# A change to a kernel

A Trainium2 kernel in raw Bass. Each change is traced through the code before it is run; then its result is given, and at the end why.

## The inputs

From the reference program:

~~~python
kernel_name = 'mk_cond_seq_d1_seqx_r2_18eb6f'
_drawn_inputs = setup_inputs
def setup_inputs(seed: int=0):
    np.random.seed(seed)
    _w = jnp.asarray
    def _rec_inputs():
        import jax
        import jax.numpy as jnp
        _rk = jax.random.key(seed)
        x = -0.0003929 + 0.9999 * jax.random.normal(jax.random.fold_in(_rk, 1), (8, 512, 512), jnp.float32)
        _lenS = 512 - jax.random.randint(jax.random.fold_in(_rk, 7), (8,), 0, max(1, 512 // 4) + 1, jnp.int32)
        _lenS2 = 512 - jax.random.randint(jax.random.fold_in(_rk, 8), (8,), 0, max(1, 512 // 4) + 1, jnp.int32)
        cond_256 = -0.0209273 + 1.04763 * jax.random.normal(jax.random.fold_in(_rk, 11), (8, 128), jnp.float32)
        return (x, cond_256)
    x, cond_256 = _rec_inputs()
    def _L0_cond_setup():
        import jax, jax.numpy as jnp
        import numpy as np
        EPS = 1e-06
        def act_quant(x):
            scale = 127.0 / jnp.clip(jnp.max(jnp.abs(x), axis=-1, keepdims=True), 1e-05, None)
            return jnp.clip(jnp.round(x * scale), -128.0, 127.0) / scale
        def weight_quant(w):
            scale = 1.0 / jnp.clip(jnp.mean(jnp.abs(w)), 1e-05, None)
            return jnp.clip(jnp.round(w * scale), -1.0, 1.0) / scale
        key = jax.random.key(seed)
        k0, k1, k2, k3, k4 = jax.random.split(key, 5)
        B, S, D, FF, C = (4, 2048, 512, 2048, 128)
        return {'x': jax.random.normal(k0, (B, S, D), jnp.float32), 'cond': jax.random.normal(k1, (B, C), jnp.float32), 'norm_w': jax.random.normal(k2, (D, C), jnp.float32) * 0.02, 'up_w': jax.random.normal(k3, (2 * FF, D), jnp.float32) * 0.02, 'down_w': jax.random.normal(k4, (D, FF), jnp.float32) * 0.02}
    _L0_cond_all = _L0_cond_setup()
    _L0_cond_in = {k: v for k, v in _L0_cond_all.items() if k in ('norm_w', 'up_w', 'down_w')}
    del _L0_cond_all
    return {'x': x, 'cond_256': cond_256, 'L0_cond_norm_w': _L0_cond_in['norm_w'], 'L0_cond_up_w': _L0_cond_in['up_w'], 'L0_cond_down_w': _L0_cond_in['down_w']}
def setup_inputs(seed=0):
    import zlib
    import numpy as np
    out = dict(_drawn_inputs(seed))
    spreads = {}
    factors = {}
    for name, (base, spread) in spreads.items():
        noise = np.random.default_rng([zlib.crc32(name.encode()), seed]).standard_normal(out[name].shape)
        drawn = base * np.exp(spread * noise) if base else spread * noise
        out[name] = jnp.asarray(drawn.astype(out[name].dtype))
    for name, factor in factors.items():
        out[name] = (out[name] * factor).astype(out[name].dtype)
    return out
~~~

## The kernel

This version passes the check below. Parts that the changes do not touch are left out, as marked.

~~~python
import concourse.bass as bass
from concourse import mybir
from contextlib import ExitStack
def gated_ffn_program(nc, x, cond, norm_w, up_w, down_w, out):
    F32, F16, I32 = mybir.dt.float32, mybir.dt.float16, mybir.dt.int32
    ALU, ACT, AX = mybir.AluOpType, mybir.ActivationFunctionType, mybir.AxisListType
    P = nc.NUM_PARTITIONS
    B, T, D = x.shape
    C = cond.shape[1]
    FF = down_w.shape[1]
    KT = D // P
    TT = T // P
    FT = FF // P
    VG = 2
    LAST = B - 1
    MAGIC = 1.5 * 2.0 ** 23
    EXPONENT = 0x7F800000
    TINY = 2.0 ** -100
    W_GAIN = 2.0 ** 13
    H_GAIN = 2.0 ** 9
    RMS_EPS = 1e-6
# ... lines 22 to 40 stand in the diff
    dw_v = down_w.rearrange("(k p) f -> k p f", p=P)
    ctx = ExitStack()
    with ctx:
# ... lines 44 to 47 left out
        def sem(name):
            return ctx.enter_context(nc.semaphore(name))
        wT = sb("wT", [P, FT, VG, 2 * KT * P], F16)
        dT = sb("dT", [P, FT, D], F16)
        h = sb("h", [P, (FT + EARLY) * T], F32)
        q = sb("q", [P, FT * T], F16)
        xT = sb("xT", [P, 2 * 2 * KT * T], F16)
        xin = sb("xin", [P, TT, D], F32)
        xres = sb("xres", [P, 2, D], F32)
        g = sb("g", [P, 2, T], F32)
        m = sb("m", [P, T], F32)
        mpart = sb("mpart", [P, T], F32)
        junk = sb("junk", [P, FF], F16)
        ident = sb("ident", [P, P], F32)
        ident16 = sb("ident16", [P, P], F16)
        ones = sb("ones", [P, P], F32)
        c_w = sb("c_w", [P, FT * VG], F32)
        inv_w = sb("inv_w", [P, FT * VG], F32)
        c_all = sb("c_all", [P, B * FT * VG], F32)
        c_b = sb("c_b", [P, B], F32)
        inv_b = sb("inv_b", [P, B], F32)
        scl = sb("scl", [P, KT * B], F32)
        bmax = sb("bmax", [P, B], F32)
        brow = sb("brow", [B, 1], F32)
        ss, ms, neg_half, r_pow, r_a, r_b, rstd, amax, amax_inv, qscale, dq = [
            sb(n, [P, TT], F32) for n in
            "ss ms neg_half r_pow r_a r_b rstd amax amax_inv qscale dq".split()]
        dwsum = sb("dwsum", [P, KT], F32)
        dwmean, sw, mdq = [sb(n, [P, 1], F32) for n in ("dwmean", "sw", "mdq")]
        wst = sb("wst", [P, WSTAGE, VG, D], F32)
        whl = sb("whl", [P, 2, VG, 2 * D], F16)
        ystage = whl[:, 0, :, :].rearrange("p v n -> p (v n)").bitcast(F32).rearrange("p (a d) -> p a d", a=2)
# ... lines 80 to 95 stand in the diff
            return scl[:, bass.ds(b + k * B, 1)]
        def x_block(ap, b):
            return ap[b] if isinstance(b, int) else ap[bass.ds(b, 1)].rearrange("o p t d -> p (o t) d")
        def x_tile(ap, b, t):
            return ap[b, :, t, :] if isinstance(b, int) else ap[bass.ds(b, 1), :, t, :].rearrange("o p d -> p (o d)")
        V = [pb("V0"), pb("V1")]
        G = [pb("G0"), pb("G1")]
        X = pb("X")
# ... lines 104 to 110 stand in the diff
        condT_psum = sem("condT_psum")
        condT_ready = sem("condT_ready")
        scl_psum = sem("scl_psum")
        scl_steps = sem("scl_steps")
# ... lines 115 to 120 stand in the diff
        pow_ready = sem("pow_ready")
        newton_steps = sem("newton_steps")
        rstd_ready = sem("rstd_ready")
        xn_ready = sem("xn_ready")
        xT_psum = sem("xT_psum")
        xhi_ready = sem("xhi_ready")
        xlo_ready = sem("xlo_ready")
# ... lines 128 to 134 left out
        c_ready = sem("c_ready")
        dw_loaded = [sem(f"dw_loaded{i}") for i in range(KT)]
        dw_sums = sem("dw_sums")
        dw_total_psum = sem("dw_total_psum")
        dw_steps = sem("dw_steps")
        dw_scale_ready = sem("dw_scale_ready")
        dw_scaled = sem("dw_scaled")
        dw_clipped = sem("dw_clipped")
        dw_rounded = sem("dw_rounded")
        dT_psum = sem("dT_psum")
        dT_ready = sem("dT_ready")
        gate_ready = sem("gate_ready")
        val_ready = sem("val_ready")
        gelu_done = sem("gelu_done")
        h_ready = sem("h_ready")
        max_ready = sem("max_ready")
        amaxT_psum = sem("amaxT_psum")
        amax_steps = sem("amax_steps")
        qscale_ready = sem("qscale_ready")
        dq_ready = sem("dq_ready")
        qscale_psum = sem("qscale_psum")
        q_scaled = sem("q_scaled")
        q_clipped = sem("q_clipped")
        q_ready = sem("q_ready")
        y_psum = sem("y_psum")
# ... lines 160 to 165 stand in the diff
            def load_w(p):
                if p >= WSTAGE:
                    sp.wait_ge(wlo_ready, VG * (p - WSTAGE + 1))
                sp.dma_start(wst[:, p % WSTAGE], up_v[p]).then_inc(w_loaded[p % WSTAGE], 16)
            def load_x(b):
# ... lines 171 to 188 stand in the diff
            load_x(1)
            for s in range(FT):
                if s + WSTAGE < FT:
                    load_w(s + WSTAGE)
                if s in DW_LOAD:
                    k = DW_LOAD[s]
                    sp.dma_start(dw[k], dw_v[k]).then_inc(dw_loaded[k], 16)
            sp.wait_ge(dT_psum, 2 * KT)
            with sp.Fori(1, LAST) as b:
# ... lines 198 to 207 stand in the diff
            pool.memset(ones[:, :], 1.0)
            pool.memset(neg_half[:, :], -0.5)
            pool.wait_ge(ident_steps, 1)
            pool.affine_select(out=ident[:, :], in_=ident[:, :], compare_op=ALU.not_equal, fill=1.0,
                               base=0, pattern=[[-1, P]], channel_multiplier=1).then_inc(ident_steps, 1)
            pool.wait_ge(ident_steps, 2)
            pool.tensor_copy(ident16[:, :], ident[:, :]).then_inc(consts_ready, 1)
            def rsqrt(b):
# ... lines 216 to 246 stand in the diff
                    act.wait_ge(wT_psum, VG * (p - 1))
                for v in (1, 0):
                    act.activation(whl[:, p % 2, v, 0:D], wst[:, p % WSTAGE, v, :], ACT.Copy,
                                   scale=inv_w[:, VG * p + v:VG * p + v + 1]).then_inc(whi_ready, 1)
            def w_out(p, v):
# ... lines 252 to 303 stand in the diff
                dve.wait_ge(squares_ready, b + 1)
                dve.tensor_scalar(ms[:, :], ss[:, :], 1.0 / D, RMS_EPS, ALU.mult, ALU.add).then_inc(ms_ready, 1)
            def refine(b):
                dve.wait_ge(pow_ready, b + 1)
                dve.tensor_tensor(r_a[:, :], r_pow[:, :], r_pow[:, :], ALU.mult).then_inc(newton_steps, 1)
                dve.wait_ge(newton_steps, 3 * b + 1)
                dve.tensor_tensor(r_b[:, :], r_a[:, :], ms[:, :], ALU.mult).then_inc(newton_steps, 1)
                dve.wait_ge(newton_steps, 3 * b + 2)
# ... lines 312 to 320 stand in the diff
                pair = slice(VG * p, VG * p + VG)
                dve.wait_ge(w_loaded[p % WSTAGE], 16 * (p // WSTAGE + 1))
                dve.tensor_reduce(inv_w[:, pair], wst[:, p % WSTAGE, :, :], AX.X, ALU.max,
                                  apply_absolute_value=True).then_inc(w_steps, 1)
                dve.wait_ge(w_steps, 3 * p + 1)
                dve.tensor_scalar(c_w[:, pair], inv_w[:, pair], TINY, 1.0 / W_GAIN, ALU.max, ALU.mult)\
                   .then_inc(w_steps, 1)
                dve.wait_ge(w_steps, 3 * p + 2)
                dve.tensor_scalar(c_w[:, pair].bitcast(I32), c_w[:, pair].bitcast(I32), EXPONENT, None,
                                  ALU.bitwise_and).then_inc(w_steps, 1)
                dve.wait_ge(w_steps, 3 * p + 3)
                dve.reciprocal(inv_w[:, pair], c_w[:, pair]).then_inc(w_scale_ready, 1)
            def w_low(p):
                for i, v in enumerate((1, 0)):
                    dve.wait_ge(whi_ready, VG * p + i + 1)
                    dve.scalar_tensor_tensor(out=whl[:, p % 2, v, D:2 * D], in0=wst[:, p % WSTAGE, v, :],
                                             scalar=inv_w[:, VG * p + v:VG * p + v + 1],
                                             in1=whl[:, p % 2, v, 0:D], op0=ALU.mult, op1=ALU.subtract)\
                       .then_inc(wlo_ready, 1)
# ... lines 340 to 410 stand in the diff
            dve.tensor_scalar(c_b[:, :].bitcast(I32), c_b[:, :].bitcast(I32), EXPONENT, None, ALU.bitwise_and)\
               .then_inc(scl_steps, 1)
            dve.wait_ge(scl_steps, 5)
            dve.reciprocal(inv_b[:, :], c_b[:, :]).then_inc(scl_steps, 1)
            dve.wait_ge(scl_steps, 6)
# ... lines 416 to 512 stand in the diff
                pe.wait_ge(wlo_ready, n + 1)
                if n >= 3:
                    pe.wait_ge(wT_ready, n - 2)
                bank = WB[n % 3][:, :].bitcast(F16)
                for j in range(2 * KT):
                    tr = pe.transpose(bank[:, j * P:(j + 1) * P], whl[:, p % 2, v, j * P:(j + 1) * P], ident16[:, :])
# ... lines 519 to 561 stand in the diff
                pe.transpose(G[0][:, k * P:(k + 1) * P], nw[:, k, :], ident[:, :])
            pe.transpose(V[0][:, 0:B], cnd, ident[0:B, 0:B]).then_inc(condT_psum, 1)
            pe.wait_ge(condT_ready, 1)
# ... lines 565 to 627 stand in the diff
    import numpy as _np
    import concourse.bacc as _bacc
    from concourse import mybir as _mybir
# ... lines 631 to 642 left out
    return r.results[0]["out_0_dram"]
~~~

## The check

Each version is built for the chip and then run in the instruction-level simulator with its race detector on. The run must end, and the outputs must be finite and agree with the reference within bounds. A version can fail by a data race, a semaphore race, a deadlock, NaN or inf, wrong values, a read of memory that it has not written, or a refusal by the build. The simulator fills memory that was never written with NaN and refuses most reads of bytes that still belong to an earlier tile.

## Change 1, to the kernel above

~~~diff
--- before.py
+++ after.py
@@ -22,19 +22,25 @@
     QMAX, QMIN, QEPS = 127.0, -128.0, 1e-5
     EARLY = 4
     PAIRS = FT // 2
-    QUANT_FROM = 1
+    QUANT_FROM = 0
     PAIR_ORDER = [(EARLY // 2 + i) % PAIRS for i in range(PAIRS)]
     XPREP_AT = {4 + k: k for k in range(KT)}
     DOWN_AFTER = {8: 0, 10: 1, 12: 2, 14: 3}
+    DOWN_AFTER_HALF = {8: 0, 11: 1}
     MAX_GROUPS = [(0, 4), (4, 4), (8, 4), (12, 3), (15, 1)]
     MAX_OPS = 2 * len(MAX_GROUPS) - 1
     MAX_AFTER = {s + n - 1: j for j, (s, n) in enumerate(MAX_GROUPS)}
     WSTAGE = 3
-    DW_LOAD = {3: 0, 4: 1, 5: 2, 6: 3}
-    DW_SUM = {6: 0, 7: 1, 8: 2, 9: 3}
-    DW_TOTAL = 10
-    DW_TERN = {11: 0, 12: 1, 13: 2, 14: 3}
-    DW_T = {12: 0, 13: 1, 14: 2, 15: 3}
+    SQUARES_0 = {0: (0, 1), 1: (2, 3)}
+    RMS_0, REFINE_0 = 2, 3
+    NORMALISE_0 = {4: (0, 1), 5: (2, 3)}
+    XPREP_AT_0 = {6 + k: k for k in range(KT)}
+    DW_LOAD = {k: k for k in range(KT)}
+    DW_SUM = {2 + k: k for k in range(KT)}
+    DW_TOTAL = 6
+    DW_SCALE = {7 + k: k for k in range(KT)}
+    DW_ROUND = {8 + k: k for k in range(KT)}
+    DW_T = {9 + k: k for k in range(KT)}
     x_v = x.rearrange("b (t p) d -> b p t d", p=P)
     out_v = out.rearrange("b (t p) d -> b p t d", p=P)
     up_v = up_w.rearrange("(v s p) d -> s p v d", v=VG, p=P)
@@ -80,16 +86,26 @@
         dw2 = sb("dw2", [P, FF], F32)
         q32 = q[:, :].bitcast(F32)
         dw = [q32[:, 0:FF], q32[:, FF:2 * FF], dw2[:, :], h[:, FT * T:(FT + EARLY) * T]]
+        ytail = wst[:, :, :, :].rearrange("p a v d -> p (a v) d")[:, 0:TT, :]
         tern = xres[:, :, :].rearrange("p a d -> p (a d)").bitcast(F16)
         nw = h[:, (FT - 1) * T:FT * T].rearrange("p (k c) -> p k c", k=KT)
         nwT = h[:, (FT - 2) * T:(FT - 1) * T].rearrange("p (k c) -> p k c", k=KT)
         cnd = h[0:B, (FT - 3) * T:(FT - 3) * T + C]
         cndT = h[:, (FT - 4) * T:(FT - 4) * T + B]
-        def h_tiles(b, s, n):
-            at = s * T + (b % 2 * FT * T if s < EARLY else 0)
-            return h[:, bass.ds(at, n * T)]
-        def xT_tile(b, part, k):
-            return xT[:, bass.ds(b % 2 * (2 * KT * T) + (part * KT + k) * T, T)]
+        class Unit:
+            def __init__(self, b, i, t, n):
+                self.b, self.i, self.tiles, self.cols = b, i, range(t, t + n), slice(t * P, (t + n) * P)
+                self.first = isinstance(i, int) and i == 0
+        def whole(b):
+            return Unit(b, b, 0, TT)
+        HALF_A = Unit(LAST, LAST, 0, TT // 2)
+        HALF_B = Unit(LAST, LAST + 1, TT // 2, TT // 2)
+        def h_tiles(u, s, n):
+            at = s * T + (u.b % 2 * FT * T if s < EARLY else 0)
+            return h[:, bass.ds(at, n * T)].rearrange("p (n t) -> p n t", t=T)[:, :, u.cols]
+        def xT_tile(b, part, k, cols=slice(0, T)):
+            at = b % 2 * (2 * KT * T) + ((part * KT + k) * T + cols.start)
+            return xT[:, bass.ds(at, cols.stop - cols.start)]
         def c_of(b, s, v):
             return c_all[:, bass.ds(b * (FT * VG) + (s * VG + v), 1)]
         def scl_of(b, k):
@@ -104,7 +120,7 @@
         S = pb("S")
         Y = [pb("Y0"), pb("Y1")]
         WB = [S, Y[0], Y[1]]
-        TAIL = [V[0], V[1], G[0], G[1]]
+        X0 = [X, V[1], G[1], Y[1]]
         consts_ready = sem("consts_ready")
         ident_steps = sem("ident_steps")
         cond_loaded = sem("cond_loaded")
@@ -115,6 +131,7 @@
         bmaxT_psum = sem("bmaxT_psum")
         bmax_psum = sem("bmax_psum")
         scl_ready = sem("scl_ready")
+        x0_loaded = [sem(f"x0_loaded{t}") for t in range(TT)]
         x_loaded = sem("x_loaded")
         squares_ready = sem("squares_ready")
         ms_ready = sem("ms_ready")
@@ -160,6 +177,7 @@
         y_done = sem("y_done")
         xres_loaded = [sem(f"xres_loaded{i}") for i in range(2)]
         ystage_free = [sem(f"ystage_free{i}") for i in range(2)]
+        tail_stored = sem("tail_stored")
         block = ctx.enter_context(nc.Block())
         @block.sync
         def _(sp):
@@ -171,18 +189,17 @@
                 sp.dma_start(xin[:, :, :], x_block(x_v, b)).then_inc(x_loaded, 16)
             def load_xres(b, t):
                 sp.dma_start(xres[:, t % 2, :], x_tile(x_v, b, t)).then_inc(xres_loaded[t % 2], 16)
-            def store_y(b, t):
-                sp.wait_ge(y_done, 4 * b + (t + 1))
-                sp.dma_start(x_tile(out_v, b, t), ystage[:, t % 2, :]).then_inc(ystage_free[t % 2], 16)
             def results(b):
                 load_xres(b, 0)
                 load_xres(b, 1)
                 for t in range(TT):
-                    store_y(b, t)
+                    sp.wait_ge(y_done, TT * b + (t + 1))
+                    sp.dma_start(x_tile(out_v, b, t), ystage[:, t % 2, :]).then_inc(ystage_free[t % 2], 16)
                     if t + 2 < TT:
                         load_xres(b, t + 2)
             load_w(0)
-            load_x(0)
+            for t in range(TT):
+                sp.dma_start(xin[:, t, :], x_tile(x_v, 0, t)).then_inc(x0_loaded[t], 16)
             for p in range(1, WSTAGE):
                 load_w(p)
             sp.wait_ge(xT_psum, KT)
@@ -198,10 +215,15 @@
                 sp.wait_ge(xT_psum, KT * b + KT)
                 load_x(b + 1)
                 results(b - 1)
+            sp.wait_ge(xT_psum, KT * B)
+            load_x(LAST)
             results(LAST - 1)
-            results(LAST)
+            for t in range(TT):
+                sp.wait_ge(y_done, TT * LAST + t + 1)
+                sp.dma_start(out_v[LAST, :, t, :], ytail[:, t, :]).then_inc(tail_stored, 16)
             for i in range(2):
-                sp.wait_ge(ystage_free[i], 16 + 16 * B * TT // 2)
+                sp.wait_ge(ystage_free[i], 16 + 16 * LAST * TT // 2)
+            sp.wait_ge(tail_stored, 16 * TT)
         @block.gpsimd
         def _(pool):
             pool.memset(ident[:, :], 0.0).then_inc(ident_steps, 1)
@@ -216,31 +238,32 @@
                 pool.wait_ge(ms_ready, b + 1)
                 pool.tensor_tensor(r_pow[:, :], ms[:, :], neg_half[:, :], ALU.pow).then_inc(pow_ready, 1)
             rsqrt(0)
-            rsqrt(1)
-            pool.wait_ge(dw_scale_ready, 1)
-            for k in range(KT):
-                pool.tensor_scalar(dw[k], dw[k], sw[:, 0:1], 1.0, ALU.mult, ALU.mult).then_inc(dw_scaled, 1)
-                pool.wait_ge(dw_scaled, k + 1)
-                pool.tensor_scalar(dw[k], dw[k], 1.0, -1.0, ALU.min, ALU.max).then_inc(dw_clipped, 1)
-            with pool.Fori(1, LAST) as b:
-                rsqrt(b + 1)
+            with pool.Fori(1, B) as b:
+                rsqrt(b)
         @block.scalar
         def _(act):
+            act.dma_start(cnd, cond).then_inc(cond_loaded, 16)
             act.dma_start(nw, norm_w.rearrange("(k p) c -> p k c", p=P)).then_inc(cond_loaded, 16)
-            act.dma_start(cnd, cond).then_inc(cond_loaded, 16)
-            def squares(b):
-                act.wait_ge(x_loaded, 16 * b + 16)
-                for t in range(TT):
+            act.preload_act_table(ACT.Gelu)
+            def squares(b, tiles=range(TT)):
+                if isinstance(b, int) and b == 0:
+                    pass
+                else:
+                    act.wait_ge(x_loaded, 16 * b)
+                for t in tiles:
+                    if isinstance(b, int) and b == 0:
+                        act.wait_ge(x0_loaded[t], 16)
                     sq = act.activation(junk[:, t * D:(t + 1) * D], xin[:, t, :], ACT.Square, accum_out=ss[:, t:t + 1])
-                sq.then_inc(squares_ready, 1)
-            def normalise(b):
+                if TT - 1 in tiles:
+                    sq.then_inc(squares_ready, 1)
+            def normalise(b, tiles=range(TT)):
                 act.wait_ge(rstd_ready, b + 1)
-                for t in range(TT):
+                for t in tiles:
                     act.activation(xin[:, t, :], xin[:, t, :], ACT.Copy, scale=rstd[:, t:t + 1])\
                        .then_inc(xn_ready, 1)
-            def x_high(b, k):
+            def x_high(b, k, bank=X):
                 act.wait_ge(xT_psum, KT * b + (k + 1))
-                act.activation(xT_tile(b, 0, k), X[:, :], ACT.Copy, scale=scl_of(b, k)).then_inc(xhi_ready, 1)
+                act.activation(xT_tile(b, 0, k), bank[:, :], ACT.Copy, scale=scl_of(b, k)).then_inc(xhi_ready, 1)
             def w_high(p):
                 act.wait_ge(w_scale_ready, p + 1)
                 if p >= 2:
@@ -252,52 +275,60 @@
                 n = VG * p + (1 - v)
                 act.wait_ge(wT_psum, n + 1)
                 act.activation(wT[:, p, v, :], WB[n % 3][:, :].bitcast(F16), ACT.Copy).then_inc(wT_ready, 1)
-            def gelu(b, s):
-                act.wait_ge(gate_ready, FT * b + (s + 1))
-                if not isinstance(b, int) or b > 0 or s >= 2:
-                    act.wait_ge(h_ready, FT * b + (s - 1))
-                act.activation(g[:, s % 2, :], G[s % 2][:, :], ACT.Gelu, scale=c_of(b, s, 1))\
+            def gelu(u, s):
+                act.wait_ge(gate_ready, FT * u.i + (s + 1))
+                if not u.first or s >= 2:
+                    act.wait_ge(h_ready, FT * u.i + (s - 1))
+                act.activation(g[:, s % 2, u.cols], G[s % 2][:, u.cols], ACT.Gelu, scale=c_of(u.b, s, 1))\
                    .then_inc(gelu_done, 1)
+            w_high(0)
             squares(0)
-            w_high(0)
-            act.wait_ge(scl_ready, 1)
-            normalise(0)
             w_out(0, 1)
             w_out(0, 0)
+            w_high(1)
+            act.wait_ge(scl_ready, 1)
             for k in range(KT):
-                x_high(0, k)
+                x_high(0, k, X0[k])
             for s in range(FT):
+                if s + 2 < FT:
+                    w_high(s + 2)
+                act.wait_ge(c_ready, s + 1)
+                gelu(whole(0), s)
                 if s + 1 < FT:
-                    w_high(s + 1)
                     w_out(s + 1, 1)
-                act.wait_ge(c_ready, s + 1)
-                gelu(0, s)
-                if s + 1 < FT:
-                    w_out(s + 1, 0)
-                if s == 1:
-                    squares(1)
-                if s == 3:
-                    normalise(1)
-                if s in XPREP_AT:
-                    x_high(1, XPREP_AT[s])
+                if s in SQUARES_0:
+                    squares(1, SQUARES_0[s])
+                if s in NORMALISE_0:
+                    normalise(1, NORMALISE_0[s])
                 if s in DW_SUM:
                     k = DW_SUM[s]
                     act.wait_ge(dw_loaded[k], 16)
-                    if k > 0:
+                    if k == 0:
+                        act.wait_ge(squares_ready, 2)
+                    else:
                         act.wait_ge(dw_sums, k)
                     act.activation(junk[:, :], dw[k], ACT.Abs, accum_out=dwsum[:, k:k + 1]).then_inc(dw_sums, 1)
+                if s in DW_SCALE:
+                    k = DW_SCALE[s]
+                    act.wait_ge(dw_scale_ready, 1)
+                    act.activation(dw[k], dw[k], ACT.Copy, scale=sw[:, 0:1]).then_inc(dw_scaled, 1)
+                if s + 1 < FT:
+                    w_out(s + 1, 0)
+                if s in XPREP_AT_0:
+                    x_high(1, XPREP_AT_0[s])
             act.wait_ge(c_ready, FT + 1)
             with act.Fori(1, LAST) as b:
                 for s in range(FT):
-                    gelu(b, s)
+                    gelu(whole(b), s)
                     if s == 0:
                         squares(b + 1)
                     if s == 3:
                         normalise(b + 1)
                     if s in XPREP_AT:
                         x_high(b + 1, XPREP_AT[s])
-            for s in range(FT):
-                gelu(LAST, s)
+            for u in (HALF_A, HALF_B):
+                for s in range(FT):
+                    gelu(u, s)
         @block.vector
         def _(dve):
             def rms(b):
@@ -312,9 +343,9 @@
                 dve.tensor_scalar(r_a[:, :], r_b[:, :], -0.5, 1.5, ALU.mult, ALU.add).then_inc(newton_steps, 1)
                 dve.wait_ge(newton_steps, 3 * b + 3)
                 dve.tensor_tensor(rstd[:, :], r_pow[:, :], r_a[:, :], ALU.mult).then_inc(rstd_ready, 1)
-            def x_low(b, k):
+            def x_low(b, k, bank=X):
                 dve.wait_ge(xhi_ready, KT * b + (k + 1))
-                dve.scalar_tensor_tensor(out=xT_tile(b, 1, k), in0=X[:, :], scalar=scl_of(b, k),
+                dve.scalar_tensor_tensor(out=xT_tile(b, 1, k), in0=bank[:, :], scalar=scl_of(b, k),
                                          in1=xT_tile(b, 0, k), op0=ALU.mult, op1=ALU.subtract)\
                    .then_inc(xlo_ready, 1)
             def w_scale(p):
@@ -340,71 +371,88 @@
             def c_first(p):
                 pair = slice(VG * p, VG * p + VG)
                 dve.tensor_scalar(c_all[:, pair], c_w[:, pair], c_b[:, 0:1], None, ALU.mult).then_inc(c_ready, 1)
-            def hidden(b, s):
-                n = FT * b + (s + 1)
+            def hidden(u, s):
+                n = FT * u.i + (s + 1)
                 dve.wait_ge(val_ready, n)
                 dve.wait_ge(gelu_done, n)
-                dve.scalar_tensor_tensor(out=h_tiles(b, s, 1), in0=V[s % 2][:, :], scalar=c_of(b, s, 0),
-                                         in1=g[:, s % 2, :], op0=ALU.mult, op1=ALU.mult).then_inc(h_ready, 1)
-            def largest(b, j):
+                dve.scalar_tensor_tensor(out=h_tiles(u, s, 1).rearrange("p n t -> p (n t)"), in0=V[s % 2][:, u.cols],
+                                         scalar=c_of(u.b, s, 0), in1=g[:, s % 2, u.cols],
+                                         op0=ALU.mult, op1=ALU.mult).then_inc(h_ready, 1)
+                if s in MAX_AFTER:
+                    largest(u, MAX_AFTER[s])
+            def largest(u, j):
                 s, n = MAX_GROUPS[j]
-                done = MAX_OPS * b + 2 * j
                 into = mpart if j > 0 else m
-                dve.wait_ge(h_ready, FT * b + (s + n))
-                if j == 0 and not (isinstance(b, int) and b == 0):
-                    dve.wait_ge(amaxT_psum, b)
+                dve.wait_ge(h_ready, FT * u.i + (s + n))
+                if j == 0 and not u.first:
+                    dve.wait_ge(amaxT_psum, u.i)
                     dve.memset(mpart[:, 0:1], 0.0)
-                dve.tensor_reduce(into[:, :], h_tiles(b, s, n).rearrange("p (j t) -> p t j", t=T), AX.X, ALU.max,
+                dve.tensor_reduce(into[:, u.cols], h_tiles(u, s, n).rearrange("p n t -> p t n"), AX.X, ALU.max,
                                   apply_absolute_value=True).then_inc(max_ready, 1)
                 if j > 0:
-                    dve.wait_ge(max_ready, done)
-                    dve.tensor_tensor(m[:, :], m[:, :], mpart[:, :], ALU.max).then_inc(max_ready, 1)
-            def quant_scale(b):
-                dve.wait_ge(amaxT_psum, b + 1)
-                dve.tensor_reduce(qscale[:, :], X[:, :].rearrange("p (t f) -> p t f", t=TT), AX.X, ALU.max)\
+                    dve.wait_ge(max_ready, MAX_OPS * u.i + 2 * j)
+                    dve.tensor_tensor(m[:, u.cols], m[:, u.cols], mpart[:, u.cols], ALU.max).then_inc(max_ready, 1)
+            def quant_scale(u):
+                t = slice(u.tiles.start, u.tiles.stop)
+                dve.wait_ge(amaxT_psum, u.i + 1)
+                dve.tensor_reduce(qscale[:, t], X[:, u.cols].rearrange("p (t f) -> p t f", f=P), AX.X, ALU.max)\
                    .then_inc(amax_steps, 1)
-                dve.wait_ge(amax_steps, 3 * b + 1)
-                dve.tensor_scalar(amax[:, :], qscale[:, :], QEPS, None, ALU.max).then_inc(amax_steps, 1)
-                dve.wait_ge(amax_steps, 3 * b + 2)
-                dve.reciprocal(amax_inv[:, :], amax[:, :]).then_inc(amax_steps, 1)
-                dve.wait_ge(amax_steps, 3 * b + 3)
-                dve.tensor_scalar(qscale[:, :], amax_inv[:, :], QMAX, None, ALU.mult).then_inc(qscale_ready, 1)
-                dve.tensor_scalar(dq[:, :], amax[:, :], mdq[:, 0:1], None, ALU.mult).then_inc(dq_ready, 1)
-            def quantise(b, i):
+                dve.wait_ge(amax_steps, 3 * u.i + 1)
+                dve.tensor_scalar(amax[:, t], qscale[:, t], QEPS, None, ALU.max).then_inc(amax_steps, 1)
+                dve.wait_ge(amax_steps, 3 * u.i + 2)
+                dve.reciprocal(amax_inv[:, t], amax[:, t]).then_inc(amax_steps, 1)
+                dve.wait_ge(amax_steps, 3 * u.i + 3)
+                dve.tensor_scalar(qscale[:, t], amax_inv[:, t], QMAX, None, ALU.mult).then_inc(qscale_ready, 1)
+                dve.tensor_scalar(dq[:, t], amax[:, t], mdq[:, 0:1], None, ALU.mult).then_inc(dq_ready, 1)
+            def quantise(u, i):
                 s = 2 * PAIR_ORDER[i]
-                n = PAIRS * b + (i + 1)
-                pair = h_tiles(b, s, 2)
-                dve.wait_ge(qscale_psum, b + 1)
-                dve.tensor_tensor(pair.rearrange("p (a t) -> p a t", a=2), pair.rearrange("p (a t) -> p a t", a=2),
-                                  S[:, :].unsqueeze(1).to_broadcast([P, 2, T]), ALU.mult).then_inc(q_scaled, 1)
+                n = PAIRS * u.i + (i + 1)
+                pair = h_tiles(u, s, 2)
+                dve.wait_ge(qscale_psum, u.i + 1)
+                dve.tensor_tensor(pair, pair, S[:, u.cols].unsqueeze(1).to_broadcast([P, 2, len(u.tiles) * P]),
+                                  ALU.mult).then_inc(q_scaled, 1)
                 dve.wait_ge(q_scaled, n)
                 dve.tensor_scalar(pair, pair, QMAX, QMIN, ALU.min, ALU.max).then_inc(q_clipped, 1)
                 dve.wait_ge(q_clipped, n)
-                dve.tensor_scalar(q[:, s * T:(s + 2) * T], pair, MAGIC, MAGIC, ALU.add, ALU.subtract)\
-                   .then_inc(q_ready, 1)
-            def y_out(b, t, bank):
-                dve.wait_ge(dq_ready, b + 1)
-                dve.wait_ge(y_psum, TT * b + (t + 1))
-                dve.wait_ge(xres_loaded[t % 2], 32 * b + 16 * (t // 2 + 1))
-                dve.wait_ge(ystage_free[t % 2], 32 * b + 16 * (t // 2 + 1))
-                dve.scalar_tensor_tensor(out=ystage[:, t % 2, :], in0=bank[:, :], scalar=dq[:, t:t + 1],
-                                         in1=xres[:, t % 2, :], op0=ALU.mult, op1=ALU.add).then_inc(y_done, 1)
+                dve.tensor_scalar(q[:, s * T:(s + 2) * T].rearrange("p (n t) -> p n t", t=T)[:, :, u.cols], pair,
+                                  MAGIC, MAGIC, ALU.add, ALU.subtract).then_inc(q_ready, 1)
+            def y_out(u, t, bank, res, stage):
+                dve.wait_ge(dq_ready, u.i + 1)
+                dve.wait_ge(y_psum, TT * u.b + (t + 1))
+                dve.scalar_tensor_tensor(out=stage, in0=bank[:, :], scalar=dq[:, t:t + 1], in1=res,
+                                         op0=ALU.mult, op1=ALU.add).then_inc(y_done, 1)
+            def behind(prev, s):
+                if s < PAIRS:
+                    quantise(prev, s)
+                after = DOWN_AFTER if len(prev.tiles) == TT else DOWN_AFTER_HALF
+                if s - 1 in after:
+                    t = after[s - 1]
+                    if prev is HALF_A:
+                        y_out(prev, t, Y[t % 2], xin[:, t, :], ytail[:, t, :])
+                    else:
+                        use = 32 * prev.b + 16 * (t // 2 + 1)
+                        dve.wait_ge(xres_loaded[t % 2], use)
+                        dve.wait_ge(ystage_free[t % 2], use)
+                        y_out(prev, t, Y[t % 2], xres[:, t % 2, :], ystage[:, t % 2, :])
             for i in range(2):
                 dve.memset(dq[:, i:i + 1], 0.0).then_inc(ystage_free[i], 16)
             w_scale(0)
             dve.wait_ge(condT_psum, 1)
             dve.tensor_copy(nwT, G[0][:, :].rearrange("p (k c) -> p k c", k=KT))
             dve.tensor_copy(cndT, V[0][:, 0:B]).then_inc(condT_ready, 1)
+            w_low(0)
             dve.wait_ge(scl_psum, 1)
             dve.tensor_scalar(scl[:, :], G[1][:, 0:KT * B], 1.0, None, ALU.add).then_inc(scl_steps, 1)
             dve.wait_ge(scl_steps, 1)
             dve.tensor_reduce(bmax[:, :], scl[:, :].rearrange("p (k b) -> p b k", b=B), AX.X, ALU.max,
                               apply_absolute_value=True).then_inc(scl_steps, 1)
             rms(0)
-            w_low(0)
             dve.wait_ge(bmaxT_psum, 1)
             dve.tensor_reduce(brow[:, :], V[1][0:B, 0:P], AX.X, ALU.max).then_inc(scl_steps, 1)
             refine(0)
+            dve.wait_ge(rstd_ready, 1)
+            for t in range(TT):
+                dve.tensor_scalar(xin[:, t, :], xin[:, t, :], rstd[:, t:t + 1], None, ALU.mult).then_inc(xn_ready, 1)
             dve.wait_ge(bmax_psum, 1)
             dve.tensor_scalar(c_b[:, :], V[0][:, 0:B], TINY, 1.0 / H_GAIN, ALU.max, ALU.mult).then_inc(scl_steps, 1)
             dve.wait_ge(scl_steps, 4)
@@ -416,97 +464,90 @@
             dve.tensor_tensor(scl[:, :].rearrange("p (k b) -> p k b", b=B), scl[:, :].rearrange("p (k b) -> p k b", b=B),
                               inv_b[:, :].unsqueeze(1).to_broadcast([P, KT, B]), ALU.mult).then_inc(scl_ready, 1)
             dve.wait_ge(scl_ready, 1)
-            c_first(0)
             w_scale(1)
             for k in range(KT):
-                x_low(0, k)
-            def down_weights(s):
-                if s == DW_TOTAL:
-                    dve.wait_ge(dw_total_psum, 1)
-                    dve.tensor_reduce(dwmean[:, :], X[:, 0:KT], AX.X, ALU.add).then_inc(dw_steps, 1)
-                    dve.wait_ge(dw_steps, 1)
-                    dve.tensor_scalar(dwmean[:, :], dwmean[:, :], 1.0 / (D * FF), QEPS, ALU.mult, ALU.max)\
-                       .then_inc(dw_steps, 1)
-                    dve.wait_ge(dw_steps, 2)
-                    dve.reciprocal(sw[:, :], dwmean[:, :]).then_inc(dw_scale_ready, 1)
-                    dve.tensor_scalar(mdq[:, :], dwmean[:, :], 1.0 / QMAX, None, ALU.mult).then_inc(dw_steps, 1)
-                if s in DW_TERN:
-                    k = DW_TERN[s]
-                    dve.wait_ge(dw_clipped, k + 1)
-                    if k > 0:
-                        dve.wait_ge(dT_psum, 2 * k)
-                    dve.tensor_scalar(tern, dw[k], MAGIC, MAGIC, ALU.add, ALU.subtract).then_inc(dw_rounded, 1)
-            def down_weights_out(s):
-                if s in DW_T:
-                    k = DW_T[s]
-                    for half in range(2):
-                        dve.wait_ge(dT_psum, 2 * k + half + 1)
-                        dve.tensor_copy(dT[:, half * PAIRS:(half + 1) * PAIRS, k * P:(k + 1) * P],
-                                        X[:, :].bitcast(F16).rearrange("p (f d) -> p f d", d=P)).then_inc(dT_ready, 1)
+                x_low(0, k, X0[k])
+            c_first(0)
+            w_low(1)
+            w_scale(2)
+            def down_mean():
+                dve.wait_ge(dw_total_psum, 1)
+                dve.tensor_reduce(dwmean[:, :], X[:, 0:KT], AX.X, ALU.add).then_inc(dw_steps, 1)
+                dve.wait_ge(dw_steps, 1)
+                dve.tensor_scalar(dwmean[:, :], dwmean[:, :], 1.0 / (D * FF), QEPS, ALU.mult, ALU.max)\
+                   .then_inc(dw_steps, 1)
+                dve.wait_ge(dw_steps, 2)
+                dve.reciprocal(sw[:, :], dwmean[:, :]).then_inc(dw_scale_ready, 1)
+                dve.tensor_scalar(mdq[:, :], dwmean[:, :], 1.0 / QMAX, None, ALU.mult).then_inc(dw_steps, 1)
+            def down_round(k):
+                dve.wait_ge(dw_scaled, k + 1)
+                dve.tensor_scalar(dw[k], dw[k], 1.0, -1.0, ALU.min, ALU.max).then_inc(dw_clipped, 1)
+                dve.wait_ge(dw_clipped, k + 1)
+                if k > 0:
+                    dve.wait_ge(dT_psum, 2 * k)
+                dve.tensor_scalar(tern, dw[k], MAGIC, MAGIC, ALU.add, ALU.subtract).then_inc(dw_rounded, 1)
+            def down_out(k):
+                for half in range(2):
+                    dve.wait_ge(dT_psum, 2 * k + half + 1)
+                    dve.tensor_copy(dT[:, half * PAIRS:(half + 1) * PAIRS, k * P:(k + 1) * P],
+                                    X[:, :].bitcast(F16).rearrange("p (f d) -> p f d", d=P)).then_inc(dT_ready, 1)
             for s in range(FT):
-                if s + 1 < FT:
-                    w_low(s + 1)
                 if s + 2 < FT:
-                    w_scale(s + 2)
+                    w_low(s + 2)
+                if s + 3 < FT:
+                    w_scale(s + 3)
                 if s + 1 < FT:
                     c_first(s + 1)
-                hidden(0, s)
-                if s in MAX_AFTER:
-                    largest(0, MAX_AFTER[s])
-                if s == 1:
+                hidden(whole(0), s)
+                if s == RMS_0:
                     rms(1)
-                if s == 2:
+                if s == REFINE_0:
                     refine(1)
-                if s in XPREP_AT:
-                    x_low(1, XPREP_AT[s])
-                down_weights_out(s)
-                down_weights(s)
+                if s in XPREP_AT_0:
+                    x_low(1, XPREP_AT_0[s])
+                if s == DW_TOTAL:
+                    down_mean()
+                if s in DW_T:
+                    down_out(DW_T[s])
+                if s in DW_ROUND:
+                    down_round(DW_ROUND[s])
             dve.wait_ge(gelu_done, FT)
             dve.tensor_tensor(c_all[:, :].rearrange("p (b n) -> p b n", b=B),
                               c_w[:, :].unsqueeze(1).to_broadcast([P, B, FT * VG]),
                               c_b[:, :].unsqueeze(2).to_broadcast([P, B, FT * VG]), ALU.mult).then_inc(c_ready, 1)
             dve.wait_ge(c_ready, FT + 1)
-            def behind(b, s):
-                if QUANT_FROM <= s < QUANT_FROM + PAIRS:
-                    quantise(b - 1, s - QUANT_FROM)
-                if s - 1 in DOWN_AFTER:
-                    t = DOWN_AFTER[s - 1]
-                    y_out(b - 1, t, Y[t % 2])
             with dve.Fori(1, LAST) as b:
+                quant_scale(whole(b - 1))
                 for s in range(FT):
-                    if s == 0:
-                        quant_scale(b - 1)
-                    hidden(b, s)
-                    if s in MAX_AFTER:
-                        largest(b, MAX_AFTER[s])
+                    hidden(whole(b), s)
                     if s == 1:
                         rms(b + 1)
                     if s == 2:
                         refine(b + 1)
                     if s in XPREP_AT:
                         x_low(b + 1, XPREP_AT[s])
-                    behind(b, s)
-            for s in range(FT):
-                if s == 0:
-                    quant_scale(LAST - 1)
-                hidden(LAST, s)
-                if s in MAX_AFTER:
-                    largest(LAST, MAX_AFTER[s])
-                behind(LAST, s)
-            quant_scale(LAST)
+                    behind(whole(b - 1), s)
+            for prev, u in ((whole(LAST - 1), HALF_A), (HALF_A, HALF_B)):
+                quant_scale(prev)
+                if prev is HALF_A:
+                    dve.wait_ge(x_loaded, 16 * B)
+                for s in range(FT):
+                    hidden(u, s)
+                    behind(prev, s)
+            quant_scale(HALF_B)
             for i in range(PAIRS):
-                quantise(LAST, i)
-            for t in range(TT):
-                y_out(LAST, t, TAIL[t])
+                quantise(HALF_B, i)
+            for t in HALF_B.tiles:
+                y_out(HALF_B, t, V[t % 2], xin[:, t, :], ytail[:, t, :])
         @block.tensor
         def _(pe):
-            def transpose_x(b, k):
+            def transpose_x(b, k, bank=X):
                 if k == 0:
                     pe.wait_ge(xn_ready, TT * b + TT)
-                if not isinstance(b, int) or b > 0 or k > 0:
+                if bank is X and not (isinstance(b, int) and b == 0):
                     pe.wait_ge(xlo_ready, KT * b + k)
                 for t in range(TT):
-                    tr = pe.transpose(X[:, t * P:(t + 1) * P], xin[:, t, k * P:(k + 1) * P], ident[:, :])
+                    tr = pe.transpose(bank[:, t * P:(t + 1) * P], xin[:, t, k * P:(k + 1) * P], ident[:, :])
                 tr.then_inc(xT_psum, 1)
             def transpose_w(p, v):
                 n = VG * p + (1 - v)
@@ -519,43 +560,54 @@
                 tr.then_inc(wT_psum, 1)
             def transpose_dw(k, half):
                 pe.wait_ge(dw_rounded, k + 1)
-                if k > 0 or half > 0:
+                if k == 0 and half == 0:
+                    pe.wait_ge(xlo_ready, 2 * KT)
+                else:
                     pe.wait_ge(dT_ready, 2 * k + half)
                 for j in range(PAIRS):
                     tr = pe.transpose(X[:, :].bitcast(F16)[:, j * P:(j + 1) * P],
                                       tern[:, (half * PAIRS + j) * P:(half * PAIRS + j + 1) * P], ident16[:, :])
                 tr.then_inc(dT_psum, 1)
-            def up(b, s, v):
-                n = FT * b + (s - 1)
+            def up(u, s, v):
                 bank, done, free = (G[s % 2], gate_ready, gelu_done) if v else (V[s % 2], val_ready, h_ready)
-                if not isinstance(b, int) or b > 0 or s >= 2:
-                    pe.wait_ge(free, n)
+                if not u.first or s >= 2:
+                    pe.wait_ge(free, FT * u.i + (s - 1))
                 for k in range(KT):
+                    if u.first and s == 0 and v:
+                        pe.wait_ge(xlo_ready, k + 1)
                     high = wT[:, s, v, k * P:(k + 1) * P]
                     low = wT[:, s, v, (KT + k) * P:(KT + k + 1) * P]
-                    pe.matmul(bank[:, :], high, xT_tile(b, 0, k), start=(k == 0), stop=False)
-                    pe.matmul(bank[:, :], high, xT_tile(b, 1, k), start=False, stop=False)
-                    mm = pe.matmul(bank[:, :], low, xT_tile(b, 0, k), start=False, stop=(k == KT - 1))
+                    pe.matmul(bank[:, u.cols], high, xT_tile(u.b, 0, k, u.cols), start=(k == 0), stop=False)
+                    pe.matmul(bank[:, u.cols], high, xT_tile(u.b, 1, k, u.cols), start=False, stop=False)
+                    mm = pe.matmul(bank[:, u.cols], low, xT_tile(u.b, 0, k, u.cols), start=False, stop=(k == KT - 1))
                 mm.then_inc(done, 1)
-            def transpose_max(b):
-                pe.wait_ge(max_ready, MAX_OPS * b + MAX_OPS)
-                pe.wait_ge(xlo_ready, KT * b + KT)
-                for t in range(TT):
+            def transpose_max(u):
+                pe.wait_ge(max_ready, MAX_OPS * u.i + MAX_OPS)
+                pe.wait_ge(xlo_ready, KT * u.b + KT)
+                for t in u.tiles:
                     tr = pe.transpose(X[:, t * P:(t + 1) * P], m[:, t * P:(t + 1) * P], ident[:, :])
                 tr.then_inc(amaxT_psum, 1)
-            def spread_scale(b):
-                pe.wait_ge(qscale_ready, b + 1)
-                for t in range(TT):
+            def spread_scale(u):
+                pe.wait_ge(qscale_ready, u.i + 1)
+                for t in u.tiles:
                     tr = pe.transpose(S[:, t * P:(t + 1) * P], qscale[:, t:t + 1].to_broadcast([P, P]), ident[:, :])
                 tr.then_inc(qscale_psum, 1)
-            def down(b, t):
-                pe.wait_ge(q_ready, PAIRS * b + PAIRS)
-                if t >= 2:
-                    pe.wait_ge(y_done, TT * b + (t - 1))
-                for s in range(FT):
-                    mm = pe.matmul(Y[t % 2][:, :], q[:, s * T + t * P:s * T + (t + 1) * P], dT[:, s, :],
-                                   start=(s == 0), stop=(s == FT - 1))
-                mm.then_inc(y_psum, 1)
+            def down(u, t, bank, steps, first, last):
+                for s in steps:
+                    mm = pe.matmul(bank[:, :], q[:, s * T + t * P:s * T + (t + 1) * P], dT[:, s, :],
+                                   start=(s == first), stop=(s == last))
+                if last in steps:
+                    mm.then_inc(y_psum, 1)
+            def behind(prev, s):
+                if s == 0:
+                    spread_scale(prev)
+                after = DOWN_AFTER if len(prev.tiles) == TT else DOWN_AFTER_HALF
+                if s in after:
+                    t = after[s]
+                    pe.wait_ge(q_ready, PAIRS * prev.i + PAIRS)
+                    if t >= 2:
+                        pe.wait_ge(y_done, TT * prev.b + (t - 1))
+                    down(prev, t, Y[t % 2], range(FT), 0, FT - 1)
             pe.wait_ge(consts_ready, 1)
             pe.wait_ge(cond_loaded, 32)
             for k in range(KT):
@@ -565,63 +617,56 @@
             for k in range(KT):
                 mm = pe.matmul(G[1][:, k * B:(k + 1) * B], nwT[:, k, :], cndT, start=True, stop=True)
             mm.then_inc(scl_psum, 1)
+            transpose_w(0, 1)
+            transpose_w(0, 0)
             pe.wait_ge(scl_steps, 2)
             pe.transpose(V[1][0:B, 0:P], bmax[:, :], ident[:, :]).then_inc(bmaxT_psum, 1)
-            transpose_w(0, 1)
-            transpose_w(0, 0)
             pe.wait_ge(scl_steps, 3)
             pe.transpose(V[0][:, 0:B], brow[:, :].to_broadcast([B, P]), ident[0:B, 0:B]).then_inc(bmax_psum, 1)
             for k in range(KT):
-                transpose_x(0, k)
-            pe.wait_ge(xlo_ready, KT)
+                transpose_x(0, k, X0[k])
             for s in range(FT):
                 for v in (1, 0):
                     pe.wait_ge(wT_ready, VG * s + 2 - v)
-                    up(0, s, v)
+                    up(whole(0), s, v)
                     if s + 1 < FT:
                         transpose_w(s + 1, v)
                     if s in DW_T:
                         transpose_dw(DW_T[s], 1 - v)
-                if s in XPREP_AT:
-                    transpose_x(1, XPREP_AT[s])
+                if s in XPREP_AT_0:
+                    transpose_x(1, XPREP_AT_0[s])
                 if s == DW_TOTAL - 1:
                     pe.wait_ge(dw_sums, KT)
                     pe.matmul(X[:, 0:KT], ones[:, :], dwsum[:, :], start=True, stop=True).then_inc(dw_total_psum, 1)
+                if s == DW_TOTAL:
+                    pe.wait_ge(dw_scale_ready, 1)
             pe.wait_ge(wT_ready, VG * FT)
             pe.wait_ge(dT_ready, 2 * KT)
-            def behind(b, s):
-                if s == 0:
-                    spread_scale(b - 1)
-                if s in DOWN_AFTER:
-                    down(b - 1, DOWN_AFTER[s])
             with pe.Fori(1, LAST) as b:
+                pe.wait_ge(xlo_ready, KT * b + KT)
                 for s in range(FT):
+                    up(whole(b), s, 1)
                     if s == 0:
-                        pe.wait_ge(xlo_ready, KT * b + KT)
-                    up(b, s, 1)
-                    if s == 0:
-                        transpose_max(b - 1)
-                    up(b, s, 0)
+                        transpose_max(whole(b - 1))
+                    up(whole(b), s, 0)
                     if s in XPREP_AT:
                         transpose_x(b + 1, XPREP_AT[s])
-                    behind(b, s)
+                    behind(whole(b - 1), s)
             pe.wait_ge(xlo_ready, KT * B)
-            for s in range(FT):
-                up(LAST, s, 1)
-                if s == 0:
-                    transpose_max(LAST - 1)
-                up(LAST, s, 0)
-                behind(LAST, s)
-            transpose_max(LAST)
-            spread_scale(LAST)
+            for prev, u in ((whole(LAST - 1), HALF_A), (HALF_A, HALF_B)):
+                for s in range(FT):
+                    up(u, s, 1)
+                    if s == 0:
+                        transpose_max(prev)
+                    up(u, s, 0)
+                    behind(prev, s)
+            transpose_max(HALF_B)
+            spread_scale(HALF_B)
             for i in range(PAIRS):
-                pe.wait_ge(q_ready, PAIRS * LAST + i + 1)
-                for s in (2 * PAIR_ORDER[i], 2 * PAIR_ORDER[i] + 1):
-                    for t in range(TT):
-                        mm = pe.matmul(TAIL[t][:, :], q[:, s * T + t * P:s * T + (t + 1) * P], dT[:, s, :],
-                                       start=(s == 2 * PAIR_ORDER[0]), stop=(s == 2 * PAIR_ORDER[-1] + 1))
-                        if s == 2 * PAIR_ORDER[-1] + 1:
-                            mm.then_inc(y_psum, 1)
+                pe.wait_ge(q_ready, PAIRS * HALF_B.i + i + 1)
+                s = 2 * PAIR_ORDER[i]
+                for t in HALF_B.tiles:
+                    down(HALF_B, t, V[t % 2], (s, s + 1), 2 * PAIR_ORDER[0], 2 * PAIR_ORDER[-1] + 1)
 _INS = ["x", "cond_256", "L0_cond_norm_w", "L0_cond_up_w", "L0_cond_down_w"]
 _OUTS = [((8, 512, 512), "float32")]
 def kernel(**inputs):
~~~

### Trace

1. Hunks in the diff's order.
 - Constants: adds `DOWN_AFTER_HALF`, `SQUARES_0`, `NORMALISE_0` and `XPREP_AT_0 = {6 + k: k}`. Moves `DW_LOAD`, `DW_SUM` and `DW_TOTAL = 6`. Sets `DW_T = {9 + k: k}`.
 - Views: `ytail` over `wst`; `Unit`, `HALF_A`, `HALF_B`; column slices in `h_tiles` and `xT_tile`.
 - Banks: `X0 = [X, V[1], G[1], Y[1]]` replaces `TAIL`. New semaphores are `x0_loaded` and `tail_stored`.
 - SP: block 0 is loaded in four pieces; block LAST is reloaded for the residual; the tail is stored from `ytail`.
 - Pool: the scaling and clipping of `dw` leave; `rsqrt` loops from 1 to B.
 - Act: new prologue order; dw scaling joins the s loop; two half units run at the end.
 - DVE: normalises block 0, takes over the clip, reorders the s loop, runs the half units.
 - PE: weight transposes come earlier, `X0` is used for block 0, and `transpose_dw`, `up` and `down` have new waits.

2. Sizes: D=512, T=512, FF=2048, B=8, P=128. So KT=4, TT=4, FT=16, PAIRS=8 and LAST=7.

3. Load counts. `load_x(1)` gives 16 on `x_loaded`, and `squares(b)` waits 16*b. The loop loads blocks 2 to 7, reaching 112; the reload gives 128, and DVE waits `16 * B` = 128. The reload itself waits `xT_psum` 32, after every transpose of block 7 has read `xin`. The counts agree.

4. Do the `X0` banks collide with the prologue? G[1] is read by DVE into `scl` (scl_steps 1) and V[1] into `brow` (scl_steps 3). PE waits scl_steps 3 before the block 0 transposes. Y[1] next takes `transpose_w(1, 1)`, n=2, which follows `up(whole(0), 0, 1)`, and that has waited `xlo_ready` 1 to 4. V[0], read into `c_b`, is rewritten by `up` only after those same waits. No collision.

5. Does the prologue stall? Act runs `w_high(0)`, `squares(0)`, and `w_out(0, ...)`. The PE transposes for the last need `wlo_ready` 2, which DVE's `w_low(0)` supplies before `scl_psum`. `w_high(1)` waits w_scale_ready 2; DVE reaches `w_scale(1)` after `scl_ready`, through pool's `rsqrt(0)` and PE's bmax transposes, neither of which needs `w_high(1)`. It moves.

6. Block 0 loop, s=0. Act `w_high(2)` waits wT_psum 2, already met. DVE `w_low(2)` then waits whi_ready 6, supplied by that call. `squares(1)` waits x_loaded 16, which follows xT_psum 4. At s=3 `refine(1)` takes pool's second `rsqrt`, and `normalise(1)` runs at s=4 and 5.

7. s=5. Act does `DW_SUM` k=3, reaching dw_sums 4. The junk buffer is guarded by `squares_ready` 2 and then by `dw_sums`. PE issues `pe.matmul(X[:, 0:KT], ones[:, :], dwsum[:, :], start=True, stop=True).then_inc(dw_total_psum, 1)`. Bank X now holds the weight totals in columns 0 to 3.

8. s=6: is that total read before X is rewritten? PE order inside the iteration is `up`, then `transpose_x(1, 0)` (since `XPREP_AT_0[6]` = 0), and only then `pe.wait_ge(dw_scale_ready, 1)`. `transpose_x(1, 0)` waits xn_ready 8 and xlo_ready 4, and neither mentions the totals. On DVE the order is `hidden`, `x_low(1, 0)`, then `down_mean()`. `x_low(1, 0)` waits xhi_ready 5, which follows xT_psum 5. So `dve.tensor_reduce(dwmean[:, :], X[:, 0:KT], ...)` always reads normalised x values, all 512 columns of X having been overwritten. The accesses are ordered through semaphores, so this is a wrong value rather than a race. The mean is floored by QEPS and stays finite, so no NaN arises here. A sum of four values over D*FF, about a million, lands near or below the floor of 1e-5, whereas the mean magnitude of weights drawn at 0.02 is about 0.016.

9. Does anything hang at s=6? PE then waits dw_scale_ready 1. DVE gets there: `w_low(8)` needs whi_ready 18 from act's `w_high(8)`, which needs w_scale_ready 9 (given at s=5) and wT_psum 14 (given by PE at s=5). `hidden(0, 6)` has its matmuls. Act's `x_high(1, 0)` follows `w_out(7, 0)`, whose transposes PE issued before its wait. All progress.

10. s=7 and 8. `transpose_x(1, 1)` waits xlo_ready 5, and `transpose_x(1, 2)` waits 6. Both are given one iteration earlier by DVE. Act scales dw[0] at s=7; DVE's `down_round(0)` at s=8 waits dw_scaled 1, clips, and writes `tern`, giving dw_rounded 1. No `xres` load shares those bytes yet, since SP still has `sp.wait_ge(dT_psum, 2 * KT)` ahead.

11. s=9 on PE, where `DW_T` begins and `XPREP_AT_0` ends. Order: `up(whole(0), 9, 1)`, `transpose_w(10, 1)`, then `transpose_dw(0, 0)` because `DW_T[9]` = 0 and 1 - v = 0. That call waits dw_rounded 1, met, and then the new branch `if k == 0 and half == 0: pe.wait_ge(xlo_ready, 2 * KT)`, that is 8. Who can have raised `xlo_ready` to 8? Block 0 gives 4; block 1 gives k=0, 1, 2 from s=6, 7, 8, for a total of 7.

12. The eighth increment is `x_low(1, 3)`, at DVE's s=9. It waits xhi_ready 8, from act's `x_high(1, 3)` at s=9, which waits xT_psum 8. That count comes from `transpose_x(1, 3)`, and PE issues it in `if s in XPREP_AT_0:` after the whole `for v in (1, 0)` loop of s=9, so behind the blocked wait on the same instruction stream. Could another engine supply it? Only `transpose_x` increments `xT_psum` and only `x_low` increments `xlo_ready`, so PE waits for its own later instruction. The rest also stop: DVE's `hidden(0, 9)` needs val_ready 10 from `up(whole(0), 9, 0)`, which is itself behind that wait.

13. Remaining places, briefly. The half units use `amaxT_psum`, `max_ready` and `q_ready` by u.i, with 7 and 8 as indices, and the counts continue. `ytail` covers `wst` slots whose readers finished in block 0. `out_v[LAST, :, t, :]` is stored after `y_done` 28+t+1. None of these is reached.

14. Weighing. Step 8 gives wrong totals on every schedule, but finite ones and without a report while running. Step 12 is a cycle on every schedule in block 0, before any output is stored, so the run cannot end and no output comparison takes place. Forecast: a deadlock at PE's wait on `xlo_ready` 8 at s=9.

Verdict before the run: it deadlocks (chance of passing: 2 in 100).

### Result

The version deadlocked.

~~~text
DeadlockException: Deadlock detected!
simulate(): machine quiescent with 24 timeline(s) still parked — deadlock:
  core 0 I-1085: parked on SemWait { wait: SyncWait { sync_type: semaphore, id: 148, ant_name: Some("val_ready"), wait_mode: sem_ge_imm, wait_value: Some(10), wait_reg: None }, receive_overhead_ns: 11 }
  core 0 I-197: parked on SemWait { wait: SyncWait { sync_type: semaphore, id: 116, ant_name: Some("ms_ready"), wait_mode: sem_ge_reg, wait_value: None, wait_reg: Some("Pool_tmp_194") }, receive_overhead_ns: 35 }
  core 0 I-2557: parked on SemWait { wait: SyncWait { sync_type: semaphore, id: 123, ant_name: Some("xlo_ready"), wait_mode: sem_ge_imm, wait_value: Some(8), wait_reg: None }, receive_overhead_ns: 29 }
[cut]
~~~

## Trying a fix

Steps 11 and 12 found the deadlock: I-2557 is PE's wait on `xlo_ready` 8, I-1085 the wait on `val_ready` 10 for `hidden(0, 9)`; the list is cut. Step 8's overwritten totals need curing too, so `transpose_x(1, 0)` must follow `down_mean` and `transpose_dw(0, 0)` must follow `x_low(1, 3)`.

~~~diff
--- before.py
+++ after.py
@@ -35,11 +35,11 @@
     RMS_0, REFINE_0 = 2, 3
     NORMALISE_0 = {4: (0, 1), 5: (2, 3)}
-    XPREP_AT_0 = {6 + k: k for k in range(KT)}
+    XPREP_AT_0 = {7 + k: k for k in range(KT)}
     DW_LOAD = {k: k for k in range(KT)}
     DW_SUM = {2 + k: k for k in range(KT)}
     DW_TOTAL = 6
     DW_SCALE = {7 + k: k for k in range(KT)}
-    DW_ROUND = {8 + k: k for k in range(KT)}
-    DW_T = {9 + k: k for k in range(KT)}
+    DW_ROUND = {10 + k: k for k in range(KT)}
+    DW_T = {11 + k: k for k in range(KT)}
     x_v = x.rearrange("b (t p) d -> b p t d", p=P)
     out_v = out.rearrange("b (t p) d -> b p t d", p=P)
~~~

Bank X now passes from the totals, read at s=6 ahead of `dw_scale_ready`, to block 1's transposes at s=7 to 10, then to `dw` at s=11 to 14. `xlo_ready` reaches 8 before PE's s=11. `down_round(k)` still follows `down_out(k - 1)` on DVE, so `dT_psum` 2*k is reachable. All entries fit below FT=16. The remaining risk is a fault in the half units or the tail, which the first run never reached. Chance of passing: 87 in 100.

The patched version passed the check.

The run confirms that the patched version ends with outputs within bounds in the simulator; it was not run on a chip. The patch cures both faults, but the run does not test the three changed table lines singly. Block 1's transposes run one iteration later, and rounding and transposing `dw` two later, so those stages give up their earlier places. The forecast's "`xlo_ready` reaches 8 before PE's s=11" is too strong: `transpose_x(1, 3)` is issued at s=10, but the eighth increment is ordered only before what follows the waits in `transpose_dw(0, 0)`.

## Why change 1 failed

The deciding rule is that a wait cannot be met by an instruction behind it on the same engine. The Trainium skill's TensorE page says that the engine pulls only LDWEIGHTS ahead and keeps the matmuls in program order, and its hang page lists unsatisfiable waits, so a chip would hang too (not run). Before the change, bank X was free in time: `XPREP_AT` ended at s=7, the totals were written at s=9 and `DW_T` began at s=12.

The trace in hindsight. Steps 11 and 12 decided the deadlock. One remark in step 1 is false, without effect on the verdict: `down` has no new waits, since its waits on `q_ready` and `y_done` moved into `behind`.

Step 8's second fault, the weight totals overwritten by `transpose_x(1, 0)` before `down_mean()`, stands in the code but no run shows its values. The patched version does not have it: PE's `pe.wait_ge(dw_scale_ready, 1)` at s=6 comes before `transpose_x(1, 0)` at s=7.

To carry over. When a change adds or moves a count wait, or moves a stage that feeds one, tally the increments that the wait needs and check that none of them depends on an instruction later on the waiting engine, also within the same iteration.
